# A change to a kernel

A Trainium2 kernel in raw Bass. Each change is traced through the code before it is run; then its result is given, and at the end why.

## The inputs

From the reference program:

~~~python
kernel_name = 'mk_sandwich_d1_jaxref_r4_55cc02'
~~~

The reference program's inputs, by name, type and shape:

~~~text
L0_attn_query: float32 [2, 2048, 256]
L0_attn_key_param: float32 [1, 32, 256]
L0_attn_Wq: float32 [256, 256]
L0_attn_bq: float32 [256]
L0_attn_Wk: float32 [256, 256]
L0_attn_bk: float32 [256]
L0_attn_Wv: float32 [256, 256]
L0_attn_bv: float32 [256]
L0_attn_Wo: float32 [256, 256]
L0_attn_bo: float32 [256]
L0_ffn_slot_query: float32 [1, 16, 256]
L0_ffn_d_Wq: float32 [256, 256]
L0_ffn_d_Wk: float32 [256, 256]
L0_ffn_d_Wv: float32 [256, 256]
L0_ffn_d_Wo: float32 [256, 256]
L0_ffn_d_bq: float32 [256]
L0_ffn_d_bk: float32 [256]
L0_ffn_d_bv: float32 [256]
L0_ffn_d_bo: float32 [256]
L0_ffn_c_Wq: float32 [256, 256]
L0_ffn_c_Wk: float32 [256, 256]
L0_ffn_c_Wv: float32 [256, 256]
L0_ffn_c_Wo: float32 [256, 256]
L0_ffn_c_bq: float32 [256]
L0_ffn_c_bk: float32 [256]
L0_ffn_c_bv: float32 [256]
L0_ffn_c_bo: float32 [256]
L0_ffn_e_ln_g: float32 [16, 256]
L0_ffn_e_ln_b: float32 [16, 256]
L0_ffn_e_W1: float32 [16, 256, 1024]
L0_ffn_e_b1: float32 [16, 1024]
L0_ffn_e_Wg: float32 [16, 256, 1024]
L0_ffn_e_bg: float32 [16, 1024]
L0_ffn_e_W2: float32 [16, 1024, 256]
L0_ffn_e_b2: float32 [16, 256]
~~~

## The kernel

This version passes the check below. Parts that the changes do not touch are left out, as marked.

~~~python
from contextlib import ExitStack
import concourse.bass as bass
from concourse import mybir
ALU = mybir.AluOpType
ACT = mybir.ActivationFunctionType
F32 = mybir.dt.float32
BF16 = mybir.dt.bfloat16
I32 = mybir.dt.int32
AX_X = mybir.AxisListType.X
P = 128
D = 256
C = D // P
NB, L = 2, 2048
NH, DH = 16, 16
NS = 32
NE, FF = 16, 1024
J = FF // P
TG = 4
GT = TG * P
NG = NB * L // GT
GB = L // GT
KT = L // P
HR = TG * NH
TOP = 8
EPS = 1e-5
FIXES = NS - TOP
EB = 3
SCALE = DH ** -0.5
def build(nc, A, out):
    with ExitStack() as ctx:
# ... lines 31 to 34 left out
        bank = [ctx.enter_context(nc.psum_tensor(f"bank{i}", [P, 512], F32)) for i in range(8)]
# ... lines 36 to 40 left out
        yn = work[:, 4096:8192].rearrange("p (t d) -> p t d", d=D)
# ... lines 42 to 71 left out
        ident = sb("ident", [P, P])
# ... lines 73 to 86 left out
        ABQ, ABK, ABV, DBQ, DBK, DBV, CBQ, CBK, CBV = range(9)
# ... lines 88 to 101 left out
        yT = sb("yT", [P, C, GT])
        d = sb("d", [P, TG * 512])
        above = sb("above", [P, TG * 512], BF16)
        top = sb("top", [P, HR, TOP])
# ... lines 106 to 128 left out
        pT = d[:, 1024:2048].rearrange("p (q n) -> p q n", q=2)
# ... lines 130 to 132 left out
        dWv = d[:, 0:512].rearrange("p (c n) -> p c n", c=C)
# ... lines 134 to 136 left out
        gT = yT[:, 0, :].rearrange("p (c m n) -> p c m n", c=C, m=2)
# ... lines 138 to 142 left out
        b1 = xin[:, 3, 0:P]
        bg = xin[:, 3, P:2 * P]
        bT1 = y[:, 3, :].rearrange("p (e g j) -> p e g j", g=2, j=J)
# ... lines 146 to 150 left out
        slotT = sb("slotT", [P, C, NB, NE])
        hidT = sb("hidT", [P, C, NB, NE])
        def over(at, n):
            return d[:, at:at + n]
# ... lines 155 to 161 stand in the diff
        newT = over(96, 64).rearrange("p (c b e) -> p c b e", c=C, b=NB)
        cKT = over(160, 64).rearrange("p (m b e) -> p m b e", m=2, b=NB)
        cVT = over(224, 64).rearrange("p (m b e) -> p m b e", m=2, b=NB)
        cWqT = spare[:, 0:512].rearrange("p (m c n) -> p m c n", m=2, c=C)
        cWq = spare[:, 512:1024].rearrange("p (c d) -> p c d", c=C)
        cbK = over(1024, 512).rearrange("p (m b h e) -> p m b h e", m=2, b=NB, h=8)
        cbV = over(1536, 512).rearrange("p (m b h e) -> p m b h e", m=2, b=NB, h=8)
# ... lines 169 to 182 left out
        w_in2 = sem("w_in2")
        w_in3 = sem("w_in3")
        q_in = sem("q_in")
# ... lines 186 to 190 left out
        consts = sem("consts")
        pe_part = sem("pe_part")
        dve_part = sem("dve_part")
# ... lines 194 to 219 left out
        o_sb = sem("o_sb")
# ... lines 221 to 226 left out
        s_sb = sem("s_sb")
# ... lines 228 to 230 left out
        pT_sb = sem("pT_sb")
        g_ps = sem("g_ps")
        slots = sem("slots")
# ... lines 234 to 238 left out
        turned = sem("turned")
        part = sem("part")
# ... lines 241 to 275 left out
        bT = bank[0:2]; bZ = bank[2:4]; bA = bank[4:6]
        psH = bank[6][:, 0:D]
        psO = bank[7][:, 0:D]
        N_W2, N_W3 = 7, 3
        (M_MISC, M_AQ, M_KQ, M_WZ, M_DK, M_DQ, M_V, M_WD) = range(1, 9)
        PREP = M_WD
        (D_Z, D_H, D_SLOT, D_T) = range(1, 5)
        ND = D_T
        (S_GT, S_ZM, S_H, S_SLOT, S_T) = range(1, 6)
        MS = S_T
# ... lines 286 to 305 left out
        def _(sp):
            def load(i, b):
                sp.dma_start(xin[:, :, :], xs[:, b, bass.ds(i * TG - b * KT, TG), :]).then_inc(xin_in, 16)
# ... lines 309 to 344 left out
            sp.wait_ge(z_ps, NG * TG)
# ... lines 346 to 350 left out
            sp.wait_ge(a_ps, KT)
# ... lines 352 to 355 left out
            for dst, src in ((lng, A['L0_ffn_e_ln_g']), (lnb, A['L0_ffn_e_ln_b']),
# ... lines 357 to 361 left out
                sp.dma_start(dst, src).then_inc(w_in2, 16)
            sp.dma_start(cWq, A['L0_ffn_c_Wq'].rearrange("(p c) n -> p c n", c=C)).then_inc(q_in, 16)
# ... lines 364 to 366 left out
            sp.wait_ge(a_ps, KT + 4)
            fetch(4)
            sp.wait_ge(a_ps, KT + 8)
            fetch(5)
            spill(4)
            sp.wait_ge(a_ps, KT + 12)
# ... lines 373 to 376 left out
            sp.wait_ge(a_ps, 2 * KT)
            fetch(8)
            spill(6)
            sp.wait_ge(o_ps, 2 * KT)
# ... lines 381 to 383 left out
            sp.wait_ge(x_new, NG)
# ... lines 385 to 388 left out
            sp.wait_ge(g_ps, KT // 2 + KT // 4)
            fetch(12)
            sp.wait_ge(pT_ps, KT)
            fetch(13)
            fetch(14)
            sp.wait_ge(g_ps, KT)
# ... lines 395 to 414 left out
            for j in range(2):
                sp.wait_ge(back[j], 16 * NG // 2)
            sp.wait_ge(stored[0], 16 * NG // 2)
            sp.wait_ge(stored[1], 16 * NG // 2)
        @block.gpsimd
        def _(pool):
            pool.memset(ident[:, :], 0.0).then_inc(consts, 1)
            pool.memset(mask[:, :], 1.0).then_inc(consts, 1)
            pool.memset(ones3[:, :], 1.0).then_inc(consts, 1)
            pool.memset(mhalf[:, :], -0.5).then_inc(consts, 1)
            pool.memset(tiny[:, :], -1e-30).then_inc(consts, 1)
            pool.memset(moved[:, :], 0.0).then_inc(consts, 1)
            for k in range(TOP):
                pool.memset(rk[:, k:k + 1], 1.0 / (k + 1)).then_inc(consts, 1)
            pool.memset(jmask[:, :, :], 1.0).then_inc(consts, 1)
            pool.memset(chain[:, :, 0], 0.0).then_inc(consts, 1)
            pool.memset(chain[:, :, 1:TOP], 1.0).then_inc(consts, 1)
            pool.memset(ones1, 1.0).then_inc(consts, 1)
            n = 10 + TOP
            pool.wait_ge(consts, n)
            pool.affine_select(out=ident[:, :], in_=ident[:, :], compare_op=ALU.not_equal, fill=1.0, base=0,
                               pattern=[[-1, P]], channel_multiplier=1).then_inc(consts, 1)
            pool.affine_select(out=mask[:, :], in_=mask[:, :], compare_op=ALU.is_ge, fill=0.0, base=0,
                               pattern=[[-DH, 8]], channel_multiplier=1).then_inc(consts, 1)
            pool.wait_ge(consts, n + 2)
            pool.affine_select(out=mask[:, :], in_=mask[:, :], compare_op=ALU.is_ge, fill=0.0, base=DH - 1,
                               pattern=[[DH, 8]], channel_multiplier=-1).then_inc(consts, 1)
            pool.wait_ge(consts, n + 3)
            pool.tensor_scalar(masks[:, :], mask[:, :], SCALE, None, ALU.mult).then_inc(consts, 1)
            pool.affine_select(out=jmask[:, :, :], in_=jmask[:, :, :], compare_op=ALU.is_ge, fill=0.0, base=0,
                               pattern=[[P, 2], [-NS, 8]], channel_multiplier=1).then_inc(consts, 1)
            pool.wait_ge(consts, n + 5)
            pool.affine_select(out=jmask[:, :, :], in_=jmask[:, :, :], compare_op=ALU.is_ge, fill=0.0, base=NS - 1,
                               pattern=[[-P, 2], [NS, 8]], channel_multiplier=-1).then_inc(consts, 1)
# ... lines 449 to 451 left out
            def roots(k, i):
                if k == 2 and not (isinstance(i, int) and i == 0):
                    hold(yn_ready, i * TG)
                hold(mean[k], i * TG + TG)
                pool.tensor_scalar(veps[:, k, :], mv[:, k, :, 1], EPS, None, ALU.add).then_inc(vare[k], 1)
                pool.tensor_scalar(shift[:, k, :], mv[:, k, :, 0], -1.0, None, ALU.mult).then_inc(vare[k], 1)
                pool.wait_ge(vare[k], i * 2 + 2)
                pool.tensor_tensor(rstd[:, k, :], veps[:, k, :], mhalf[:, :], ALU.pow).then_inc(root[k], 1)
                pool.wait_ge(root[k], i + 1)
                pool.tensor_tensor(shift[:, k, :], shift[:, k, :], rstd[:, k, :], ALU.mult).then_inc(rst[k], 1)
# ... lines 462 to 486 left out
            roots(0, 0)
            roots(0, 1)
            with pool.Fori(0, GB - 1) as i:
                subtract(i, 0)
                roots(0, i + 2)
                lower(i, 0)
            subtract(GB - 1, 0)
            roots(0, GB + 1)
            lower(GB - 1, 0)
            pool.wait_ge(dve_part, PREP)
            values(0)
            for i in range(GB, NG):
                g = i - GB
                subtract(i, 1)
                if g > 0:
                    roots(1, g - 1)
                if i + 2 < NG:
                    roots(0, i + 2)
                if g > 0:
                    roots(2, g - 1)
                if i < NG - 1:
                    lower(i, 1)
                values(g + 1)
            roots(1, 3)
            roots(2, 3)
            values(5)
            for g in range(GB, NG - 2):
                roots(1, g)
                values(g + 2, range(2))
                roots(2, g)
                values(g + 2, range(2, TG))
# ... lines 518 to 525 stand in the diff
                    pool.wait_ge(up_ps, it * 3 + (q - 2))
# ... lines 527 to 537 stand in the diff
            for q in range(NE % EB):
                lay_by(NE // EB, q)
            def weigh(j, q):
                for u in range(2):
                    pool.wait_ge(c_rs, j * 2 + (u + 1))
# ... lines 543 to 560 left out
            with pool.Fori(1, NG // 2) as h:
                combine(h * 2, 0)
                combine(h * 2 + 1, 1)
            pool.wait_ge(c_norm, (NG - 1) * TG)
            out_roots(NG - 1)
        @block.scalar
        def _(act):
# ... lines 568 to 577 left out
            def put_yT(i, guard=True):
# ... lines 579 to 581 left out
                for c in range(C):
                    act.activation(yT[:, c, :], bT[c][:, :], ACT.Copy, bias=1.0).then_inc(yT_sb, 1)
            def put_scores(i, b, tiles):
                for t in tiles:
                    act.wait_ge(z_ps, i * TG + (t + 1))
                    act.activation(scr[b][:, :, bass.ds(i * TG + (t - b * KT), 1), :].rearrange("p h o s -> p (h o) s"),
                                   bZ[t % 2][:, :].rearrange("p (h s) -> p h s", h=NH), ACT.Copy).then_inc(z_sb, 1)
# ... lines 589 to 599 left out
            def take_a(n):
# ... lines 601 to 603 left out
                act.activation(aT[:, n % 2, :], bA[n % 2][:, :], ACT.Relu).then_inc(a_sb, 1)
            def take_h(n):
# ... lines 606 to 608 left out
                act.activation(hoT[:, n % 2, :, :].rearrange("p m n -> p (m n)"), psH, ACT.Copy).then_inc(h_sb, 1)
            def take_o(n):
# ... lines 611 to 614 left out
                act.activation(o[:, g % 2, n % TG, :], psO, ACT.Copy).then_inc(o_sb, 1)
            def norm_o(g):
                act.wait_ge(rst[1], g + 1)
                for t in range(TG):
                    scaled(1, t, o[:, g % 2, t, :], o[:, g % 2, t, :]).then_inc(o_norm, 1)
            def second_norm(g):
                act.wait_ge(rst[2], g + 1)
                if g >= GB:
                    act.wait_ge(g_ps, 2 * (g - GB) + 2)
                for t in range(TG):
                    scaled(2, t, yn[:, (g % GB) * TG + t, :], x[:, g * TG + t, :]).then_inc(yn_ready, 1)
            def put_norm(g):
                b, at = g // GB, (g % GB) * GT
                act.wait_ge(ynT_ps, g + 1)
                for c in range(C):
                    act.activation(ynT[:, b, c, at:at + GT], bT[c][:, :], ACT.Copy, bias=1.0).then_inc(ynT_sb, 1)
            def put_slot_scores(g):
                at = (g % GB) * GT
                for m in range(2):
                    act.wait_ge(s_ps, g * 2 + (m + 1))
                    act.activation(s_all[:, m, at:at + GT], bT[m][:, :], ACT.Copy).then_inc(s_sb, 1)
# ... lines 636 to 639 left out
            def exponential_of_part(late, m):
                act.wait_ge(maxed, NMX + (13 if late else 6))
                half = slice(2 * GT, 4 * GT) if late else slice(0, 2 * GT)
                act.activation(s_all[:, m, half], s_all[:, m, half], ACT.Exp, bias=nmax[:, m:m + 1],
                               accum_out=(ssum if late else asum)[:, m:m + 1]).then_inc(exped, 1)
            def fading():
                act.wait_ge(maxed, NMX + 13)
                act.activation(fade[:, :], fade[:, :], ACT.Exp).then_inc(exped, 1)
            def put_probabilities(n):
# ... lines 649 to 655 stand in the diff
            put_yT(0, guard=False)
            norm_y(1)
            put_scores(0, 0, range(TG))
            put_yT(1)
# ... lines 660 to 740 left out
            put_norm(1)
# ... lines 742 to 744 left out
            put_slot_scores(1)
            norm_o(2)
# ... lines 747 to 759 left out
            second_norm(2)
            put_norm(2)
            norm_o(3)
            put_slot_scores(2)
            second_norm(3)
            for n in range(KT, 2 * KT + 2):
                if n < 2 * KT:
                    take_a(n)
                if KT < n <= 2 * KT:
                    take_h(n - 1)
                if n == 17:
                    put_norm(3)
                if n == 18:
                    put_slot_scores(3)
                if n in (20, 21):
                    exponential(n - 20)
                if 22 <= n < 30:
# ... lines 777 to 798 stand in the diff
                exponential_of_part(True, m)
            fading()
            for n in range(12, 16):
                put_probabilities(n)
# ... lines 803 to 811 left out
            def outs(j, q, guard=True):
                for u in range(2):
                    act.wait_ge(c_pT_ps, j * 2 + (u + 1))
                    act.activation(cpT[:, u, :], bA[u][:, :], ACT.Copy).then_inc(c_pT_sb, 1)
                for u in range(2):
# ... lines 817 to 819 left out
                    act.activation(co[:, q, 2 * u:2 * u + 2, :], bank[6 + u][:, :], ACT.Copy).then_inc(co_sb, 1)
# ... lines 821 to 829 left out
            act.activation(Wc[:, 1, :, :].rearrange("p c n -> p (c n)"), bank[2][:, :], ACT.Copy).then_inc(laid, 1)
# ... lines 831 to 846 left out
        def _(pe):
# ... lines 848 to 886 left out
            def project(n):
                pe.wait_ge(h_sb, n + 1)
                if n >= 1:
                    pe.wait_ge(o_sb, n)
                if n < KT:
                    pe.matmul(psO, ones3[:, :], ab3[:, :], start=True, stop=False)
                for m in range(2):
                    mm = pe.matmul(psO, hoT[:, n % 2, m, :], aWo[:, m, :], start=(m == 0 and n >= KT), stop=(m == 1))
# ... lines 895 to 905 left out
            def turn_norm(g):
                gb = g % GB
                pe.wait_ge(yn_ready, (g + 1) * TG)
                if g == 0:
                    pe.wait_ge(yT_sb, 2 * NG)
                else:
                    pe.wait_ge(s_sb, 2 * g)
                for t in range(TG):
                    for c in range(C):
                        mm = pe.transpose(bT[c][:, t * P:(t + 1) * P], yn[:, gb * TG + t, c::C], ident[:, :])
                mm.then_inc(ynT_ps, 1)
            def slot_scores(g):
                b, gb = g // GB, g % GB
                pe.wait_ge(ynT_sb, 2 * (g + 1))
                for m in range(2):
                    for c in range(C):
                        mm = pe.matmul(bT[m][:, :], Wd[:, c, m * P:(m + 1) * P], ynT[:, b, c, gb * GT:(gb + 1) * GT],
                                       start=(c == 0), stop=(c == C - 1))
                    mm.then_inc(s_ps, 1)
            def turn_p(n):
# ... lines 926 to 949 stand in the diff
            def to_slots(b, step):
                pe.wait_ge(dve_part, PREP + b * MS + (S_GT, S_ZM, S_H, S_SLOT)[step])
                if step == 0:
                    for m in range(2):
                        for c in range(C):
                            mm = pe.matmul(bZ[0][:, m * P:(m + 1) * P], gT[:, c, m, :], dWv[:, c, m * P:(m + 1) * P],
                                           start=(c == 0), stop=(c == C - 1))
                elif step == 1:
                    if b == 0:
                        for m in range(2):
                            mm = pe.matmul(bZ[1][:, m * NE:(m + 1) * NE], zm[:, m, :], sel[:, :], start=True, stop=True)
                    else:
                        for m in range(2):
                            mm = pe.matmul(bZ[1][:, m * NE:(m + 1) * NE], za[:, m, :], sel[:, :], start=(m == 0), stop=False)
                        for m in range(2):
                            mm = pe.matmul(bZ[1][:, m * NE:(m + 1) * NE], zm[:, m, :], sel[:, :], start=False, stop=(m == 1))
                elif step == 2:
                    for m in range(2):
                        mm = pe.matmul(bZ[0][0:NE, 0:D], hT[:, m, :], dWo[:, m, :], start=(m == 0), stop=(m == 1))
                else:
                    for c in range(C):
                        pe.transpose(bZ[1][:, c * NE:(c + 1) * NE], slot[:, c::C], ident[0:NE, 0:NE])
                        mm = pe.transpose(bZ[1][:, 32 + c * NE:32 + (c + 1) * NE], hid[:, c::C], ident[0:NE, 0:NE])
                mm.then_inc(pe_part, 1)
            pe.wait_ge(consts, 16 + TOP)
            pe.wait_ge(w_in, 16 * N_W0)
            for c in range(C):
                pe.transpose(bank[7][:, c * NS:(c + 1) * NS], kp[:, c::C], ident[0:NS, 0:NS])
                pe.transpose(bank[7][:, 64 + c * NE:64 + (c + 1) * NE], sq[:, c::C], ident[0:NE, 0:NE])
                pe.transpose(bank[7][:, 96 + c * NE:96 + (c + 1) * NE], b2[:, c::C], ident[0:NE, 0:NE])
            pe.transpose(bank[7][:, 128:146], brow, ident[0:18, 0:18]).then_inc(pe_part, 1)
            def turn_weight(w, bk):
                for m in range(2):
                    for c in range(C):
                        mm = pe.transpose(bank[bk][:, (m * 2 + c) * P:(m * 2 + c + 1) * P], w[:, c, m * P:(m + 1) * P],
                                          ident[:, :])
                mm.then_inc(pe_part, 1)
            turn_weight(aWq, 5)
            pe.wait_ge(dve_part, M_MISC)
# ... lines 989 to 994 left out
            pe.wait_ge(dve_part, M_KQ)
# ... lines 996 to 1000 left out
            pe.wait_ge(dve_part, M_WZ)
# ... lines 1002 to 1014 left out
            pe.wait_ge(dve_part, M_DQ)
# ... lines 1016 to 1025 left out
            pe.wait_ge(dve_part, PREP)
# ... lines 1027 to 1039 left out
            turn_norm(0)
            heads_of(1, range(5, TG + 2))
            slot_scores(0)
            scores_of(7, range(2, TG))
            heads_of(2, range(5))
            turn_norm(1)
            heads_of(2, range(5, TG + 2))
            slot_scores(1)
            heads_of(3)
            turn_norm(2)
            slot_scores(2)
            for n in range(KT, 2 * KT + 2):
                heads_step(n, KT, 2 * KT)
                if n == 17:
                    turn_norm(3)
                if n == 18:
                    slot_scores(3)
                if n == 22:
                    pe.wait_ge(w_in2, 16 * N_W2)
                if 22 <= n < 30:
# ... lines 1060 to 1106 stand in the diff
                return slots_of[n % R]
            def grow(e):
                q = e % 3
                pe.wait_ge(hcol_ready, e + 1)
                if e >= EB:
                    pe.wait_ge(ug_sb, e - 2)
                pair = [weights(3 * e), weights(3 * e + 1)]
                for c in range(C):
                    for k in range(4):
                        g, half = k // 2, k % 2
                        mm = pe.matmul(bank[q][32 * k:32 * k + 32, :], hcol[:, q, c, :],
# ... lines 1118 to 1120 left out
            def turn_up(e, q):
                pe.wait_ge(ug_sb, e + 1)
                for j in range(4):
                    mm = pe.transpose(bank[3 + q][:, j * P:(j + 1) * P], ugT[q][:, j * P:(j + 1) * P], ident[:, :])
# ... lines 1125 to 1172 left out
            pe.wait_ge(dve_part, CS + 1)
            fold_queries(0)
            pe.wait_ge(dve_part, CS + 2)
            fold_values(0)
            pe.wait_ge(dve_part, CS + 3)
            fold_queries(1)
            fold_values(1)
            pe.wait_ge(dve_part, CS + 4)
            def scores(j):
                b = j // GB
                for t in range(TG):
# ... lines 1184 to 1186 left out
                    ps = bank[u][:, (t % 2) * D:(t % 2 + 1) * D]
# ... lines 1188 to 1192 left out
            def outputs(j):
# ... lines 1194 to 1203 left out
                for u in range(2):
# ... lines 1205 to 1207 left out
                    for v in range(2):
                        ps = bank[6 + u][:, v * D:(v + 1) * D]
# ... lines 1210 to 1215 left out
            pe.wait_ge(dve_part, CS + 5)
            for j in range(NG):
                if j + 2 == GB:
                    pe.wait_ge(laid, 1)
                    pe.wait_ge(dve_part, CS + 6)
# ... lines 1221 to 1224 left out
        def _(v):
# ... lines 1226 to 1229 left out
            def own(ins, wait=True):
                steps[0] += 1
                ins.then_inc(prep, 1)
                if wait:
                    v.wait_ge(prep, steps[0])
# ... lines 1235 to 1253 left out
            v.wait_ge(consts, 16 + TOP)
# ... lines 1255 to 1269 left out
            v.tensor_copy(miscT[:, :], bank[7][:, 0:146]).then_inc(dve_part, 1)
            v.wait_ge(pe_part, M_AQ)
            def raised(k, dst, ps, column, finish):
                own(v.tensor_reduce(lift[:, k, :], ps.rearrange("p (m n) -> p m n", m=2), AX_X, ALU.add))
                own(v.tensor_tensor(lift[:, k, :], bcol[:, column, :], lift[:, k, :], ALU.subtract))
                own(v.tensor_scalar(lift[:, k, :], lift[:, k, :], 1.0 / D, None, ALU.mult))
                for m in range(2):
                    r_ = v.tensor_scalar(dst[:, m, :, :].rearrange("p c q -> p (c q)"), ps[:, m * 256:(m + 1) * 256],
                                         lift[:, k, m:m + 1], None, ALU.add)
                    if m == 0:
                        own(r_, wait=False)
                finish(r_)
            v.wait_ge(dve_part, M_MISC)
            raised(0, aWqT, bank[5][:, :], ABQ, lambda r_: r_.then_inc(dve_part, 1))
            v.wait_ge(dve_part, M_AQ)
            v.wait_ge(pe_part, M_KQ)
            for m in range(2):
                own(v.tensor_scalar(aKT[:, m, :], bank[4][:, m * NS:(m + 1) * NS], bcol[:, ABK, m:m + 1], None, ALU.add), wait=m == 1)
            own(spread(bdK[:, 0, :, :], aKT[:, 0, :], masks), wait=False)
            spread(bdK[:, 1, :, :], aKT[:, 1, :], masks).then_inc(dve_part, 1)
            for m in range(2):
                own(v.tensor_copy(aKT4[:, m, :].rearrange("p (j s) -> p j s", j=4),
                                  aKT[:, m, :].unsqueeze(1).broadcast_to([P, 4, NS])), wait=False)
            v.wait_ge(pe_part, M_WZ)
            own(v.tensor_copy(Wz[:, 0, :], bZ[0][:, :]), wait=False)
            v.tensor_copy(Wz[:, 1, :], bZ[1][:, :]).then_inc(dve_part, 1)
            def fold_dispatch():
                v.wait_ge(pe_part, M_DK)
                raised(1, dWkT, bank[5][:, :], DBK, lambda r_: r_.then_inc(dve_part, 1))
                v.wait_ge(pe_part, M_DQ)
                for m in range(2):
                    own(v.tensor_scalar(dQT[:, m, :], bank[4][:, 64 + m * NE:64 + (m + 1) * NE], bcol[:, DBQ, m:m + 1], None,
                                        ALU.add), wait=m == 1)
                own(spread(bdQ[:, 0, :, :], dQT[:, 0, :], masks), wait=False)
                spread(bdQ[:, 1, :, :], dQT[:, 1, :], masks).then_inc(dve_part, 1)
                v.wait_ge(pe_part, M_V)
                v.tensor_copy(vrep[:, :, :].rearrange("p h e -> p (h e)"), bank[6][:, 0:D]).then_inc(dve_part, 1)
            def keep_dispatch():
                v.wait_ge(pe_part, M_WD)
                v.tensor_copy(Wd[:, :, :].rearrange("p c n -> p (c n)"), bank[4][:, :]).then_inc(dve_part, 1)
# ... lines 1310 to 1319 left out
            def threshold(i):
# ... lines 1321 to 1329 left out
                v.tensor_reduce(tau[:, :], top[:, :, :], AX_X, ALU.max).then_inc(cum, 1)
# ... lines 1331 to 1401 left out
            def output_statistics(g):
                for t in range(TG):
                    v.wait_ge(o_sb, g * TG + (t + 1))
# ... lines 1405 to 1408 left out
            def keep_output(n):
                g, t = n // TG, n % TG
                v.wait_ge(o_ps, n + 1)
                v.tensor_tensor(o[:, g % 2, t, :], psO, abo, ALU.add).then_inc(o_sb, 1)
                v.wait_ge(o_sb, n + 1)
# ... lines 1414 to 1418 left out
            def join(g):
                v.wait_ge(o_norm, g * TG + TG)
                tiles = x[:, g * TG:(g + 1) * TG, :]
                v.tensor_tensor(tiles, tiles, o[:, g % 2, :, :], ALU.add).then_inc(x_new, 1)
                v.wait_ge(x_new, g + 1)
                if g > 0:
                    v.wait_ge(rst[2], g)
                statistics(2, g, lambda t: x[:, g * TG + t, :])
            def group_maximum(g):
                at = (g % GB) * GT
                for m in range(2):
                    v.wait_ge(s_sb, 2 * g + m + 1)
                    v.tensor_reduce(pmax[:, m, g % GB:g % GB + 1], s_all[:, m, at:at + GT], AX_X, ALU.max).then_inc(maxed, 1)
# ... lines 1432 to 1441 left out
            def late_maximum():
                v.wait_ge(maxed, NMX + 10)
                v.tensor_reduce(smax[:, :], pmax[:, :, 2:GB + 1], AX_X, ALU.max).then_inc(maxed, 1)
                v.wait_ge(maxed, NMX + 11)
                v.wait_ge(exped, 4)
                v.tensor_scalar(nmax[:, :], smax[:, :], -1.0, None, ALU.mult).then_inc(maxed, 1)
                v.tensor_tensor(fade[:, :], pmax[:, :, GB], smax[:, :], ALU.subtract).then_inc(maxed, 1)
# ... lines 1449 to 1455 stand in the diff
                v.tensor_tensor(share[:, :], fade[:, :], asum[:, :], ALU.mult).then_inc(merged, 1)
                v.wait_ge(merged, 1)
                v.tensor_tensor(ssum[:, :], ssum[:, :], share[:, :], ALU.add).then_inc(merged, 1)
                v.wait_ge(merged, 2)
                v.reciprocal(rsum[:, :], ssum[:, :]).then_inc(merged, 1)
                v.wait_ge(merged, 3)
                v.tensor_tensor(share[:, :], fade[:, :], rsum[:, :], ALU.mult).then_inc(merged, 1)
                v.wait_ge(merged, 4)
# ... lines 1464 to 1470 stand in the diff
                p0, s0 = PREP + b * ND, b * NSL
                if step == 0:
                    if b == 0:
                        v.wait_ge(exped, 2)
                        v.reciprocal(rsum[:, :], ssum[:, :]).then_inc(slots, 1)
                    else:
# ... lines 1477 to 1484 stand in the diff
                        z_ = v.scalar_tensor_tensor(out=zm[:, m, :].rearrange("p (h j) -> p h j", h=8),
                                                    in0=bZ[0][:, m * P:(m + 1) * P].rearrange("p (h j) -> p h j", h=8),
                                                    scalar=rsum[:, m:m + 1],
                                                    in1=mask[:, :].unsqueeze(2).broadcast_to([P, 8, DH]),
                                                    op0=ALU.mult, op1=ALU.mult)
                        z_.then_inc((slots, dve_part)[m], 1)
                elif step == 2:
                    v.wait_ge(pe_part, p0 + D_H)
                    for m in range(2):
                        h_ = v.tensor_scalar(hT[:, m, :], bZ[1][:, m * NE:(m + 1) * NE], bcol[:, DBV, m:m + 1], None, ALU.add)
                        h_.then_inc((slots, dve_part)[m], 1)
                elif step == 3:
                    v.wait_ge(pe_part, p0 + D_SLOT)
                    v.tensor_tensor(slot, bZ[0][0:NE, 0:D], sq[:, :], ALU.add).then_inc(slots, 1)
                    v.wait_ge(slots, s0 + 5)
                    v.bn_stats(sstats[:, :], slot).then_inc(smean, 1)
                    v.wait_ge(smean, 2 * b + 1)
                    v.bn_aggr(smv[:, :], sstats[:, :]).then_inc(smean, 1)
                    v.wait_ge(smean, 2 * b + 2)
                    v.wait_ge(srst, 2 * b + 2)
                    v.tensor_scalar(hid, slot, smv[:, 0:1], srstd[:, 0:1], ALU.subtract, ALU.mult).then_inc(slots, 1)
                    v.wait_ge(slots, s0 + 6)
                    v.tensor_tensor(hid, hid, lng, ALU.mult).then_inc(slots, 1)
                    v.wait_ge(slots, s0 + 7)
                    v.tensor_tensor(hid, hid, lnb, ALU.add).then_inc(dve_part, 1)
                else:
                    v.wait_ge(pe_part, p0 + D_T)
                    v.tensor_copy(slotT[:, :, b, :], bZ[1][:, 0:32].rearrange("p (c e) -> p c e", c=C)).then_inc(slots, 1)
                    v.tensor_copy(hidT[:, :, b, :], bZ[1][:, 32:64].rearrange("p (c e) -> p c e", c=C)).then_inc(dve_part, 1)
                    v.wait_ge(slots, s0 + NSL)
# ... lines 1515 to 1518 left out
            own(split3(ab3[:, :], bo3))
# ... lines 1520 to 1537 left out
            for i in range(GB, NG):
# ... lines 1539 to 1541 left out
                if i + 2 < NG:
                    first_statistics(i + 2)
                if i + 1 < NG:
# ... lines 1545 to 1548 left out
                if 0 < g < 3:
                    join(g - 1)
                settle(i, 1, False, last=i == NG - 1)
                if g == 3:
                    join(g - 1)
                if i + 1 < NG:
                    sort_top(i + 1, range(2, TG))
                    threshold(i + 1)
                if 1 < g < 3:
                    group_maximum(g - 2)
            output_statistics(3)
            check(1)
            group_maximum(1)
            join(3)
            group_maximum(2)
            v.wait_ge(abo_in, 16)
            for n in range(KT + 2, 2 * KT + 2):
                keep_output(n - 2)
                if n == 19:
                    group_maximum(3)
                    batch_maximum()
# ... lines 1570 to 1595 stand in the diff
                own(v.tensor_tensor(slotT[:, :, b, :], slotT[:, :, b, :], b2T, ALU.add), wait=b == NB - 1)
            def keep_down(e):
                v.wait_ge(down_ps, e + 1)
                v.tensor_copy(dn, bank[6][:, 0:D]).then_inc(dn_sb, 1)
# ... lines 1600 to 1604 left out
            def expert(h, k, first=False):
# ... lines 1606 to 1611 left out
                v.tensor_tensor(pre.rearrange("p g (a j) b -> p (g a) j b", a=2),
                                bank[3 + q][:, :].rearrange("p (j k x) -> p k j x", j=4, k=4)[:, :, :, 0:NB],
                                bT1[:, bass.ds(e, 1), :, :].rearrange("p o g (a j) -> p (o g a) j", a=2).unsqueeze(3)
                                .broadcast_to([P, 4, 4, NB]), ALU.add).then_inc(pred, 1)
                v.wait_ge(silued, e + 1)
# ... lines 1617 to 1622 stand in the diff
                    expert(h, k)
            keep_down(NE - 1)
            add_down(NE - 1)
            v.wait_ge(pe_part, CP + 2)
            for m in range(2):
                own(v.tensor_scalar(cKT[:, m, :, :], bank[0][:, m * 32:(m + 1) * 32].rearrange("p (b e) -> p b e", b=NB),
                                    bcol[:, CBK, m:m + 1], None, ALU.add), wait=m == 1)
            own(spread(cbK[:, 0, 0, :, :], cKT[:, 0, 0, :], masks), wait=False)
            spread(cbK[:, 1, 0, :, :], cKT[:, 1, 0, :], masks).then_inc(dve_part, 1)
            for m in range(2):
                own(v.tensor_scalar(cVT[:, m, :, :], bank[0][:, 64 + m * 32:64 + (m + 1) * 32].rearrange("p (b e) -> p b e", b=NB),
                                    bcol[:, CBV, m:m + 1], None, ALU.add), wait=m == 1)
            own(spread(cbV[:, 0, 0, :, :], cVT[:, 0, 0, :], mask), wait=False)
            spread(cbV[:, 1, 0, :, :], cVT[:, 1, 0, :], mask).then_inc(dve_part, 1)
            own(spread(cbK[:, 0, 1, :, :], cKT[:, 0, 1, :], masks), wait=False)
            own(spread(cbK[:, 1, 1, :, :], cKT[:, 1, 1, :], masks), wait=False)
            own(spread(cbV[:, 0, 1, :, :], cVT[:, 0, 1, :], mask), wait=False)
            spread(cbV[:, 1, 1, :, :], cVT[:, 1, 1, :], mask).then_inc(dve_part, 1)
            v.wait_ge(pe_part, CP + 3)
            v.tensor_copy(Wc[:, 0, :, :].rearrange("p c n -> p (c n)"), bank[1][:, :]).then_inc(dve_part, 1)
            def keep_values(b):
                v.wait_ge(pe_part, CP + (4, 6)[b])
                r_ = v.scalar_tensor_tensor(out=Vc[:, b, :, :], in0=cbo[:, :].unsqueeze(1).broadcast_to([P, 2, D]),
                                            scalar=1.0 / NH, in1=bank[(4, 3)[b]][:, :].rearrange("p (m n) -> p m n", m=2),
                                            op0=ALU.mult, op1=ALU.add)
                r_.then_inc(dve_part, 1)
            def soften(j, q):
                for u in range(2):
                    v.wait_ge(c_ps, j * 2 + (u + 1))
                    ps = bank[u][:, :].rearrange("p (r e) -> p r e", e=NE)
                    cm = cmax[:, u * 32:(u + 1) * 32]
                    v.tensor_reduce(cm, ps, AX_X, ALU.max).then_inc(c_max, 1)
                    v.wait_ge(c_max, j * 2 + (u + 1))
                    v.tensor_tensor(prob[:, q, 2 * u:2 * u + 2, :].rearrange("p t (h e) -> p (t h) e", e=NE), ps,
# ... lines 1657 to 1727 left out
~~~

## The check

Each version is built for the chip and then run in the instruction-level simulator with its race detector on. The run must end, and the outputs must be finite and agree with the reference within bounds. A version can fail by a data race, a semaphore race, a deadlock, NaN or inf, wrong values, a read of memory that it has not written, or a refusal by the build. The simulator fills memory that was never written with NaN and refuses most reads of bytes that still belong to an earlier tile.

## Change 1, to the kernel above

~~~diff
--- before.py
+++ after.py
@@ -155,7 +155,7 @@
         pre = over(0, 32).rearrange("p (g j b) -> p g j b", g=2, b=NB)
         gate = over(32, 32).rearrange("p (g j b) -> p g j b", g=2, b=NB)
         ug = xin[:, 0:3, :].rearrange("p q (j x) -> p q j x", x=32)
-        hcol = over(160, 192).rearrange("p (q c x) -> p q c x", q=EB, c=C)
+        hcol = top[:, :, :].rearrange("p r k -> p (r k)")[:, 0:192].rearrange("p (q c x) -> p q c x", q=EB, c=C)
         spare = above[:, :].bitcast(F32)
         ugT = (over(1024, 512), over(1536, 512), Wz[:, 0, :])
         dn = y[:, 0, :]
@@ -518,8 +518,9 @@
             roots(1, 6)
             roots(2, 6)
             roots(1, 7)
+            roots(2, 7)
+            pool.memset(hcol, 0.0).then_inc(consts, 1)
             slot_root(0)
-            roots(2, 7)
             slot_root(1)
             def lay_by(it, q, first=False):
                 if not first:
@@ -527,11 +528,10 @@
                 pool.tensor_copy(hcol[:, q, :, 0:NB], hidT[:, :, :, bass.ds(it * 3 + q, 1)].rearrange("p c b o -> p c (b o)"))\
                     .then_inc(hcol_ready, 1)
             pool.wait_ge(dve_part, PREP + 2 * MS)
-            pool.memset(hcol, 0.0).then_inc(consts, 1)
-            pool.memset(ug, 0.0).then_inc(consts, 1)
-            pool.wait_ge(consts, 18 + TOP)
+            pool.wait_ge(consts, 17 + TOP)
             for q in range(EB):
                 lay_by(0, q, first=True)
+            pool.memset(ug, 0.0).then_inc(consts, 1)
             with pool.Fori(1, NE // EB) as it:
                 for q in range(EB):
                     lay_by(it, q)
@@ -649,7 +649,7 @@
                 act.wait_ge(pT_ps, n + 1)
                 if n >= 2:
                     act.wait_ge(g_ps, n - 1)
-                act.activation(pT[:, n % 2, :], bZ[1][:, :], ACT.Copy).then_inc(pT_sb, 1)
+                act.activation(pT[:, n % 2, :], (bZ[1] if n < KT // 2 else bA[n % 2])[:, :], ACT.Copy).then_inc(pT_sb, 1)
             norm_y(0, guard=False)
             for dst, src, s in first_by_scalar[-5:]:
                 act.dma_start(dst, src).then_inc(s, 16)
@@ -777,22 +777,23 @@
                     put_probabilities(n - 22)
                 if n in (22, 26, 30):
                     norm_o(n // TG - 1)
-                if n in (24, 28, 32):
+                if n in (24, 28):
                     second_norm(n // TG - 2)
-                if n == 33:
-                    exponential_of_part(False, 0)
-                if n in (25, 29, 33):
+                if n in (25, 29):
                     put_norm(n // TG - 2)
                 if n in (26, 30):
                     put_slot_scores(n // TG - 2)
-            norm_o(7)
-            exponential_of_part(False, 1)
-            put_slot_scores(6)
+            for m in range(2):
+                exponential_of_part(False, m)
             put_probabilities(8)
             put_probabilities(9)
+            second_norm(6)
+            norm_o(7)
+            put_norm(6)
             put_probabilities(10)
+            put_slot_scores(6)
+            put_probabilities(11)
             second_norm(7)
-            put_probabilities(11)
             put_norm(7)
             put_slot_scores(7)
             for m in range(2):
@@ -926,24 +927,27 @@
                 b, k = n // (KT // 2), n % (KT // 2)
                 if n in (0, 8, 12):
                     pe.wait_ge(exped, {0: 2, 8: 4, 12: 6}[n])
-                if n >= 1:
+                if 1 <= n < 8:
                     pe.wait_ge(pT_sb, n)
+                if n >= 10:
+                    pe.wait_ge(pT_sb, n - 1)
+                ps = bZ[1] if n < 8 else bA[n % 2]
                 for u in range(2):
                     for m in range(2):
-                        mm = pe.transpose(bZ[1][:, (u * 2 + m) * P:(u * 2 + m + 1) * P],
+                        mm = pe.transpose(ps[:, (u * 2 + m) * P:(u * 2 + m + 1) * P],
                                           s_all[:, m, (2 * k + u) * P:(2 * k + u + 1) * P], ident[:, :])
                 mm.then_inc(pT_ps, 1)
             def mix_p(n):
                 pe.wait_ge(pT_sb, n + 1)
                 if n == 8:
-                    pe.wait_ge(dve_part, PREP + S_GT)
+                    pe.wait_ge(o_sb, 2 * KT)
                 if n == 12:
                     pe.wait_ge(part, 2)
                 first, end = ((0, KT) if n < 8 else (0, 8) if n < 12 else (8, KT))
                 for u in range(2):
                     kt = 2 * (n % (KT // 2)) + u
                     for c in range(C):
-                        mm = pe.matmul(bZ[0][:, c * 2 * P:(c + 1) * 2 * P], yn[:, kt, c::C],
+                        mm = pe.matmul((bZ[0] if n < 8 else bank[7])[:, c * 2 * P:(c + 1) * 2 * P], yn[:, kt, c::C],
                                        pT[:, n % 2, u * 2 * P:(u + 1) * 2 * P],
                                        start=(kt == first and c == 0), stop=(kt == end - 1 and c == C - 1))
                 mm.then_inc(g_ps, 1)
@@ -1060,47 +1064,50 @@
                     turn_p(n - 22)
                 if 22 < n <= 30:
                     mix_p(n - 23)
-                if n in (25, 29, 33):
+                if n in (25, 29):
                     turn_norm(n // TG - 2)
                 if n in (26, 30):
                     slot_scores(n // TG - 2)
-                if n >= 31:
-                    to_slots(0, n - 31)
-            slot_scores(6)
-            to_slots(0, 3)
-            pe.wait_ge(w_in2, 16 * N_W2)
-            pe.wait_ge(q_in, 16)
-            for m in range(2):
-                for c in range(C):
-                    pe.transpose(bank[6][:, (m * 2 + c) * P:(m * 2 + c + 1) * P], cWq[:, c, m * P:(m + 1) * P], ident[:, :])
-            for g, rows_ in ((0, b1), (1, bg)):
-                mm = pe.transpose(bank[7][:, g * P:(g + 1) * P], rows_, ident[:, :])
-            mm.then_inc(turned, 1)
-            pe.wait_ge(dve_part, PREP + MS)
             turn_p(8)
             turn_p(9)
             mix_p(8)
+            turn_norm(6)
             turn_p(10)
             mix_p(9)
-            turn_norm(7)
+            slot_scores(6)
             turn_p(11)
             mix_p(10)
-            slot_scores(7)
             mix_p(11)
+            to_slots(0, 0)
+            turn_norm(7)
             pe.wait_ge(part, 2)
             for m in range(2):
                 for c in range(C):
-                    mm = pe.matmul(bA[0][:, m * P:(m + 1) * P], gT[:, c, m, :], dWv[:, c, m * P:(m + 1) * P],
+                    mm = pe.matmul(psH[:, m * P:(m + 1) * P], gT[:, c, m, :], dWv[:, c, m * P:(m + 1) * P],
                                    start=(c == 0), stop=(c == C - 1))
             mm.then_inc(part_ps, 1)
+            to_slots(0, 1)
+            slot_scores(7)
+            to_slots(0, 2)
+            pe.wait_ge(q_in, 16)
+            pe.wait_ge(s_sb, 2 * NG)
+            for m in range(2):
+                for c in range(C):
+                    pe.transpose(bT[0][:, (m * 2 + c) * P:(m * 2 + c + 1) * P], cWq[:, c, m * P:(m + 1) * P], ident[:, :])
+            for g, rows_ in ((0, b1), (1, bg)):
+                mm = pe.transpose(bT[1][:, g * P:(g + 1) * P], rows_, ident[:, :])
+            mm.then_inc(turned, 1)
             turn_p(12)
-            for n in range(12, 15):
+            turn_p(13)
+            mix_p(12)
+            to_slots(0, 3)
+            for n in range(13, 15):
                 turn_p(n + 1)
                 mix_p(n)
             mix_p(15)
+            pe.wait_ge(dve_part, PREP + MS)
             for step in range(4):
                 to_slots(1, step)
-            pe.wait_ge(dve_part, PREP + 2 * MS)
             pe.wait_ge(dve_part, PREP + 2 * MS)
             def weights(n):
                 pe.wait_ge(e_in[n % R], 16 * (n // R + 1))
@@ -1449,7 +1456,7 @@
             def keep_early_sums():
                 v.wait_ge(g_ps, 12)
                 for c in range(C):
-                    v.tensor_copy(gT[:, c, :, :], bZ[0][:, c * 2 * P:(c + 1) * 2 * P].rearrange("p (m n) -> p m n", m=2))\
+                    v.tensor_copy(gT[:, c, :, :], bank[7][:, c * 2 * P:(c + 1) * 2 * P].rearrange("p (m n) -> p m n", m=2))\
                         .then_inc(part, 1)
             def merge():
                 v.wait_ge(exped, 7)
@@ -1464,7 +1471,7 @@
                 v.wait_ge(part_ps, 1)
                 for m in range(2):
                     v.scalar_tensor_tensor(out=za[:, m, :].rearrange("p (h j) -> p h j", h=8),
-                                           in0=bA[0][:, m * P:(m + 1) * P].rearrange("p (h j) -> p h j", h=8),
+                                           in0=psH[:, m * P:(m + 1) * P].rearrange("p (h j) -> p h j", h=8),
                                            scalar=share[:, m:m + 1], in1=mask[:, :].unsqueeze(2).broadcast_to([P, 8, DH]),
                                            op0=ALU.mult, op1=ALU.mult).then_inc(merged, 1)
             def to_slots(b, step):
@@ -1477,8 +1484,9 @@
                         v.sem_inc(slots, 1)
                     v.wait_ge(slots, s0 + 1)
                     v.wait_ge(g_ps, (b + 1) * (KT // 2))
-                    v.tensor_copy(gT[:, 0, :, :], bZ[0][:, 0:2 * P].rearrange("p (m n) -> p m n", m=2)).then_inc(slots, 1)
-                    v.tensor_copy(gT[:, 1, :, :], bZ[0][:, 2 * P:4 * P].rearrange("p (m n) -> p m n", m=2)).then_inc(dve_part, 1)
+                    ps = bZ[0] if b == 0 else bank[7]
+                    v.tensor_copy(gT[:, 0, :, :], ps[:, 0:2 * P].rearrange("p (m n) -> p m n", m=2)).then_inc(slots, 1)
+                    v.tensor_copy(gT[:, 1, :, :], ps[:, 2 * P:4 * P].rearrange("p (m n) -> p m n", m=2)).then_inc(dve_part, 1)
                 elif step == 1:
                     v.wait_ge(pe_part, p0 + D_Z)
                     for m in range(2):
@@ -1570,26 +1578,31 @@
                 if n == 22:
                     v.wait_ge(w_in2, 16 * N_W2)
                     own(v.tensor_tensor(sq[:, :], sq[:, :], dbo, ALU.add))
-                if n in (23, 27, 31):
+                if n in (23, 27):
                     join(n // TG - 1)
-                if n in (27, 31):
-                    group_maximum(n // TG - 2)
+                if n == 27:
+                    group_maximum(4)
                 if n == 31:
+                    group_maximum(5)
                     early_maximum()
-                if n >= 30:
-                    to_slots(0, n - 30)
+                if n == 32:
+                    join(6)
+            to_slots(0, 0)
             join(7)
             group_maximum(6)
-            to_slots(0, 4)
+            keep_early_sums()
+            to_slots(0, 1)
+            to_slots(0, 2)
+            group_maximum(7)
+            late_maximum()
+            to_slots(0, 3)
+            merge()
             v.wait_ge(turned, 1)
-            raised(2, cWqT, bank[6][:, :], CBQ, lambda r_: own(r_, wait=False))
-            v.tensor_copy(bT1.rearrange("p e g j -> p g e j"), bank[7][:, 0:2 * P].rearrange("p (g e j) -> p g e j", g=2, j=J))\
+            raised(2, cWqT, bT[0][:, :], CBQ, lambda r_: own(r_, wait=False))
+            v.tensor_copy(bT1.rearrange("p e g j -> p g e j"), bT[1][:, 0:2 * P].rearrange("p (g e j) -> p g e j", g=2, j=J))\
                 .then_inc(hbias, 1)
             v.wait_ge(hbias, 1)
-            keep_early_sums()
-            group_maximum(7)
-            late_maximum()
-            merge()
+            to_slots(0, 4)
             for step in range(5):
                 to_slots(1, step)
             for b in range(NB):
@@ -1617,6 +1630,7 @@
                 v.tensor_tensor(ug[:, q, :, 0:NB], gate[:, 0, :, :], gate[:, 1, :, :], ALU.mult).then_inc(ug_ready, 1)
                 if not first:
                     add_down(e - 1)
+            v.wait_ge(consts, 18 + TOP)
             expert(0, 0, first=True)
             with v.Fori(0, 5) as h:
                 for k in range(1, 4):
~~~

### Trace

1. The hunks, in order.
   - Line 155: `hcol` moves from `d` columns 160 to 351 to the first 192 columns of `top`.
   - Pool, 518: `roots(2, 7)` and the `hcol` memset come before `slot_root(0)`.
   - Pool, 527: the wait becomes `17 + TOP`, and the `ug` memset follows the first three `lay_by`.
   - Scalar, 649: `put_probabilities` reads `bA[n % 2]` for n >= 8.
   - Scalar, 777: groups 6 and 7 are woven around probabilities 8 to 11.
   - PE, 926: `turn_p` writes `bA[n % 2]` for n >= 8; `mix_p` uses `bank[7]` for n >= 8, with a wait on `o_sb`.
   - PE, 1060: `to_slots(0, ...)` leaves the loop; the batch-0 slot steps come after `mix_p(11)`; the early-part product goes to `psH`; the weight turns go to `bT`.
   - Vector, 1449, 1464, 1477: sources become `bank[7]` and `psH`.
   - Vector, 1570: new order of `join`, `group_maximum`, `to_slots`, `keep_early_sums` and `merge`.
   - Vector, 1617: a wait on `consts` for `18 + TOP` before the first expert.

2. `hcol` in `top`. `top` is [128, 64, 8] in F32, 512 columns, so 192 fit. Could the memset land on live thresholds? It follows `roots(2, 7)`, which holds `mean[2]` to 32. That count comes from `statistics(2, 7)` in `join(7)`, after all printed Vector `threshold` calls; `join(7)` needs `o_norm` 32 from the late `norm_o(7)`. The printed accesses to `top` are therefore ordered.

3. Counts on `consts`. There are 18 opening increments with TOP = 8, then 6 from the selects and the scale, giving 24 = 16 + TOP. The `hcol` memset makes 25, which is the pool wait `17 + TOP`. The `ug` memset makes 26, which is Vector's new wait. Only the pool increments, so no second source can meet a wait. `lay_by(0, q, first=True)` skips its guard, so the pool reaches the `ug` memset without needing Vector past its wait.

4. `turn_p` on `bA`. For n = 8 and 9 there is no wait on `pT_sb`. Can `take_a(30)` or `take_a(31)` still be reading? n = 8 waits for `exped` 4, from `exponential_of_part(False, m)`, which stands behind every `take_a` on the scalar queue. n = 10 waits for `pT_sb` 9, the read of `bA[0]` for 8; n = 11 waits for 10; n = 12 for 11. These are exactly the earlier readers of the same bank.

5. `mix_p(8)` on `bank[7]`. `psO` lives there and `keep_output(31)` is its last reader. `pe.wait_ge(o_sb, 2 * KT)` is 32, which `keep_output(31)` completes. The start flag is set at kt = 0, c = 0 only. The Trainium skill's PSUM page says this clears the bits of the whole bank in the written quadrants, so c = 1 overwrites on its first visit. The accumulation is sound.

6. Order of scalar and PE up to `mix_p(11)`, tested for a cycle.
   - `turn_norm(6)` needs `yn_ready` 28 from `second_norm(6)`, which follows `put_probabilities(9)`; `turn_p(9)` comes earlier on PE.
   - `second_norm(6)` needs `rst[2]` 7, from `roots(2, 6)` after `join(6)` at n = 32.
   - `slot_scores(6)` needs `ynT_sb` 14 from `put_norm(6)`, behind `norm_o(7)`, whose `roots(1, 7)` needs the last `keep_output`.
   - `put_probabilities(10)` needs `pT_ps` 11, which PE gives before `slot_scores(6)`.
   - `turn_p(11)` needs `pT_sb` 10, and `mix_p(11)` needs 12, from `put_probabilities(11)` with `g_ps` 10.
   No cycle appears in the printed lines; PE reaches `mix_p(11)` and gives `g_ps` 12.

7. The buffer `gT`, which is a view of `yT[:, 0, :]` and has a single copy. Vector's `to_slots(0, 0)` waits for `g_ps` 8, copies `bZ[0]` into both halves of `gT`, and the second copy raises `dve_part` to PREP + S_GT. The reader is PE's `to_slots(0, 0)`: it waits for that value and multiplies `gT[:, c, m, :]` by `dWv` into `bZ[0]`, four matmuls, and the last raises `pe_part`.

   When does that reader run? PE now has `mix_p(10)`, `mix_p(11)`, `to_slots(0, 0)`, `turn_norm(7)`. The reader is therefore issued after the increment that takes `g_ps` from 11 to 12.

8. When is `gT` written again? After `to_slots(0, 0)`, Vector runs `join(7)`, `group_maximum(6)`, `keep_early_sums()`, and only then `to_slots(0, 1)`. The printed body of `keep_early_sums` is `v.wait_ge(g_ps, 12)` followed by two copies from `bank[7]` into `gT[:, c, :, :]`, each raising `part`.

   Does something make those copies wait for the four matmuls? `join(7)` waits for `o_norm` 32, from scalar. `group_maximum(6)` waits for `s_sb` 13 and 14, which answer to `slot_scores(6)`, earlier on PE than `mix_p(11)`. The wait on `g_ps` 12 is met when `mix_p(11)` finishes, one place before the reader. The wait on `pe_part` for D_Z, which proves the matmuls done, stands in `to_slots(0, 1)`, after the copies.

   In the version before, `keep_early_sums` came after `to_slots(0, 4)`, behind every batch-0 `pe_part` wait. The move took that ordering away.

9. Does the reverse side close it? PE's `pe.wait_ge(part, 2)` stands after `to_slots(0, 0)` and guards the early-part product. So the overwrite of `gT` on Vector and the read of `gT` on PE both follow `mix_p(11)` with no semaphore between them. The Trainium skill's overview says the engines run in parallel and synchronize only through semaphores, and that unsynchronized access to one memory is a hazard. If Vector wins, batch 0 takes batch 1's early sums as well.

10. The remaining places. `to_slots(1, 0)` rewrites `gT` after `merge`, which waits for `part_ps` 1, so the early product has finished. The turns into `bT[0]` and `bT[1]` wait for `s_sb` 16, past `put_slot_scores(7)`. `maxed` keeps the order group 4, group 5, early, group 6, group 7, late, so NMX + 6, + 10 and + 13 still mean the same. Some SP and fetch lines are left out and are not judged.

11. Weighing. The bank moves and the new home of `hcol` hold on the printed lines. The fault is the second write of `gT` in `keep_early_sums`, unordered with the matmuls of PE's `to_slots(0, 0)`. The missing order holds on every schedule, so the race detector should meet it ahead of any comparison of values; wrong slots would be its consequence. The forecast is a data race on `gT`.

Verdict before the run: it fails with a data race (chance of passing: 4 in 100).

### Result

The version failed with a data race.

~~~text
RaceCondition: Single-core race (core 0)
WRITE(yT) without proper synchronization with prior op READ(yT) which is PE instruction #679, but this WRITE is only synchronized with PE instructions through #678.
Prior Instruction I-2578 :  PE Matmult wait:S[dve_part]>=9 out=[dt.float32@bank2_set:[[512, 128], [1, 128]]] in=[dt.float32@d_set:[[2048, 128], [1, 128]], dt.float32@yT_set:[[1024, 128], [1, 128]]] start_tensor_calc=True stop_tensor_calc=False tile_size=(128, 128) tile_position=(0, 0) 
Current Instruction I-4810 : DVE TensorCopy wait:S[g_ps]>=12 out=[dt.float32@yT_set:[[1024, 128], [1, 256]]] in=[dt.float32@bank7_set:[[512, 128], [1, 256]]]  update:S[part]++1
~~~

## Trying a fix

Steps 7 to 9 found this fault. DVE I-4810, the `yT` copy in `keep_early_sums`, waits for `g_ps` >= 12 and is ordered only through PE #678; I-2578 is #679, the first `gT` matmul of `to_slots(0, 0)`. The `pe_part` wait in Vector's `to_slots(0, 1)` must precede the copies.

~~~diff
--- before.py
+++ after.py
@@ -1591,6 +1591,6 @@
             join(7)
             group_maximum(6)
+            to_slots(0, 1)
             keep_early_sums()
-            to_slots(0, 1)
             to_slots(0, 2)
             group_maximum(7)
~~~

The wait for PREP + D_Z comes from the last of the four matmuls, so both copies now follow every read of the batch-0 `gT`. No cycle shows: PE reaches that increment without `part`, and Vector gives `part` 2 before PE waits for S_ZM. Each semaphore keeps its total. The risk lies in left-out fetches: `g_ps` 12 no longer implies `slot_scores(7)`, so a buffer freed on that count might race. It likely frees only part of `yn`, and a pass is likelier. Chance of passing: 80 in 100.

The patched version passed the check.

The run confirms that the new order clears the race and that no second fault stops the check; the patched version was not run on a chip. The patch cures the fault. The copies now also stand behind the two `zm` products, which this fault does not require. A bare wait on `pe_part` for PREP + D_Z before `keep_early_sums()` would order them too. What the fetch on `g_ps` 12 refills was a guess at left-out lines.

## Why change 1 failed

The rule that engines run in parallel and are ordered only by semaphores is in the Trainium skill's overview, which calls unsynchronized access to the same memory a real hazard. A chip could feed batch 1's sums into batch 0's slots; how often is not known.

The trace in hindsight. The forecast was right. Steps 7 to 9 decided it: one copy of `gT`, a writer that waits for `g_ps` 12, a reader issued just after that increment, and the D_Z wait placed too late.

Recounted: the pool's 18 + 6 = 24 = 16 + TOP, then 25 and 26; `yn_ready` 28, `ynT_sb` 14 and `o_sb` 32 agree with the code.

Step 10 leaves some SP and fetch lines unjudged, and steps 2 and 6 rest partly on left-out bodies. The patched version keeps the bank moves and the new `hcol` and passes, which settles those doubts for the simulator.

To carry over. When a change moves a block that refills a single-copy buffer ahead of other steps on its engine, check that it still stands behind a semaphore raised by the last reader on the other engine, or by something ordered after that reader; a count raised by the instruction issued just before that reader does not cover it.
